# A change to a kernel

A Trainium2 kernel in Tile for eight cores. Each change is traced through the code before it is run; then its result is given, and at the end why.

## The inputs

From the reference program:

~~~python
kernel_name = 'mk_adj_preln_d1_adj_r2_b0ef6a'
_drawn_inputs = setup_float32
def setup_float32(seed: int=0):
    np.random.seed(seed)
    _w = jnp.asarray
    def _rec_inputs():
        import jax
        import jax.numpy as jnp
        _gk = jax.random.key(0)
        x = 7.22e-05 + 1 * jax.random.normal(jax.random.fold_in(_gk, 1), (8, 1024, 512), jnp.float32)
        _a = jax.random.bernoulli(jax.random.fold_in(_gk, 2), 0.0078125, (8, 1024, 1024))
        _a = jnp.logical_or(_a, jnp.swapaxes(_a, -1, -2))
        _a = jnp.logical_or(_a, jnp.eye(1024, dtype=bool))
        _af = _a.astype(jnp.float32)
        _af = _af * jax.random.uniform(jax.random.fold_in(_gk, 3), (8, 1024, 1024), jnp.float32, 0.05, 4.42607)
        adj = _af
        return (x, adj)
    x, adj = _rec_inputs()
    def _L0_gnn_setup():
        import jax, jax.numpy as jnp
        import numpy as np
        NUM_HEADS = 16
        key = jax.random.key(0)
        ks = jax.random.split(key, 7)
        B, N, D = (16, 256, 512)
        return {'x': jax.random.normal(ks[0], (B, N, D), dtype=jnp.float32), 'spatial_encoding': jax.random.normal(ks[1], (B, N, N), dtype=jnp.float32), 'edge_encoding': jax.random.normal(ks[2], (B, N, N), dtype=jnp.float32), 'Wq': jax.random.normal(ks[3], (D, D), dtype=jnp.float32) * D ** (-0.5), 'Wk': jax.random.normal(ks[4], (D, D), dtype=jnp.float32) * D ** (-0.5), 'Wv': jax.random.normal(ks[5], (D, D), dtype=jnp.float32) * D ** (-0.5), 'Wo': jax.random.normal(ks[6], (D, D), dtype=jnp.float32) * D ** (-0.5)}
    _L0_gnn_all = _L0_gnn_setup()
    _L0_gnn_in = {k: v for k, v in _L0_gnn_all.items() if k in ('Wq', 'Wk', 'Wv', 'Wo')}
    del _L0_gnn_all
    return {'x': x, 'adj': adj, 'L0_gnn_Wq': _L0_gnn_in['Wq'], 'L0_gnn_Wk': _L0_gnn_in['Wk'], 'L0_gnn_Wv': _L0_gnn_in['Wv'], 'L0_gnn_Wo': _L0_gnn_in['Wo']}
def setup_float32(seed=0):
    import zlib
    import numpy as np
    out = dict(_drawn_inputs(seed))
    spreads = {}
    factors = {'L0_gnn_Wq': 3.005, 'L0_gnn_Wk': 2.957}
    for name, (base, spread) in spreads.items():
        noise = np.random.default_rng([zlib.crc32(name.encode()), seed]).standard_normal(out[name].shape)
        drawn = base * np.exp(spread * noise) if base else spread * noise
        out[name] = jnp.asarray(drawn.astype(out[name].dtype))
    for name, factor in factors.items():
        out[name] = (out[name] * factor).astype(out[name].dtype)
    return out
def setup_inputs():
    return {k: jnp.asarray(v).astype(jnp.bfloat16) for k, v in setup_float32(0).items()}
~~~

## The kernel

This version passes the check below.

~~~python
import concourse.bass as bass
import concourse.tile as tile
from concourse import mybir
from concourse.masks import make_identity
BF = mybir.dt.bfloat16
F32 = mybir.dt.float32
ALU = mybir.AluOpType
ACTF = mybir.ActivationFunctionType
AX = mybir.AxisListType
def input_shard_spec():
    core = ("core_a", "core_b", "hbm")
    return {"x": (core, None, None), "adj": (core, None, None)}
def kernel(tc, ins, outs):
    nc = tc.nc
    out = outs[0]
    x = ins["x"][0]
    adj = ins["adj"][0]
    Wq, Wk, Wv, Wo = (ins["L0_gnn_W" + c] for c in "qkvo")
    SCALE = 512.0 ** -0.5
    NCH, CW = 4, 256
    groups = [list(range(8))]
    with (
        tc.sbuf_pool(name="const", bufs=1) as cp,
        tc.sbuf_pool(name="work", bufs=2) as wp,
        tc.sbuf_pool(name="pbuf", bufs=10) as pp,
        tc.psum_pool(name="ring", bufs=3) as ring,
        tc.psum_pool(name="misc", bufs=2) as misc,
    ):
        ident = cp.tile([128, 128], BF, name="ident")
        make_identity(nc, ident[:])
        x_sb = cp.tile([128, 8, 512], BF, name="x_sb")
        w_sb = {n: cp.tile([128, 4, 512], BF, name="w_" + n) for n in "qkvo"}
        adj_sb = cp.tile([128, 8, 1024], BF, name="adj_sb")
        xr = x.rearrange("(b p) d -> p b d", p=128)
        adjr = adj.rearrange("(b p) m -> p b m", p=128)
        wr = {n: w[:, :].rearrange("(b p) k -> p b k", p=128) for n, w in zip("qkvo", (Wq, Wk, Wv, Wo))}
        for b in range(0, 8, 2):
            nc.sync.dma_start(out=x_sb[:, b:b + 2, :], in_=xr[:, b:b + 2, :])
        for n in "qk":
            nc.scalar.dma_start(out=w_sb[n][:, 0, :], in_=wr[n][:, 0, :])
        nc.scalar.dma_start(out=adj_sb[:, 0:2, :], in_=adjr[:, 0:2, :])
        nc.sync.dma_start(out=w_sb["v"][:], in_=wr["v"])
        for n in "qk":
            nc.sync.dma_start(out=w_sb[n][:, 1:4, :], in_=wr[n][:, 1:4, :])
        for c in range(1, 4):
            nc.sync.dma_start(out=adj_sb[:, 2 * c:2 * c + 2, :], in_=adjr[:, 2 * c:2 * c + 2, :])
        nc.sync.dma_start(out=w_sb["o"][:], in_=wr["o"])
        hT = cp.tile([128, 4, 1024], BF, name="hT")
        wT = {n: cp.tile([128, 4, 4, 128], BF, name="wT_" + n) for n in "qk"}
        wvT = cp.tile([128, 4, 512], BF, name="wvT")
        woT = cp.tile([128, 4, 512], BF, name="woT")
        qT = cp.tile([128, 4, 1024], BF, name="qT")
        kT = cp.tile([128, 4, 1024], BF, name="kT")
        v_sb = cp.tile([128, 8, 16, 33], BF, name="v_sb")
        nc.gpsimd.memset(v_sb[:], 1.0)
        def w_transpose(n, dblk, eng):
            ps = misc.tile([128, 4, 128], BF, name="ps", tag="misc")
            for kb in range(4):
                nc.tensor.transpose(ps[:, kb, :], w_sb[n][:, dblk, kb * 128:(kb + 1) * 128], ident[:])
            eng(wT[n][:, dblk], ps[:])
        def wv_transpose(eng):
            for db in range(4):
                ps = misc.tile([128, 4, 128], BF, name="ps", tag="misc")
                for kb in range(4):
                    nc.tensor.transpose(ps[:, kb, :], w_sb["v"][:, db, kb * 128:(kb + 1) * 128], ident[:])
                eng(wvT[:, :, db * 128:(db + 1) * 128], ps[:])
        def wo_transpose(eng):
            for jb in range(4):
                ps = misc.tile([128, 4, 128], BF, name="ps", tag="misc")
                for db in range(4):
                    nc.tensor.transpose(ps[:, db, :], w_sb["o"][:, jb, db * 128:(db + 1) * 128], ident[:])
                eng(woT[:, :, jb * 128:(jb + 1) * 128], ps[:])
        E = [None] * NCH
        def make_E(c):
            e = wp.tile([128, 8, CW], BF, name="E", tag="E")
            for half in range(2):
                ps = misc.tile([128, 4, CW], BF, name="ps", tag="misc")
                for mb in range(4):
                    m = half * 4 + mb
                    for nb in range(2):
                        nc.tensor.transpose(
                            ps[:, mb, nb * 128:(nb + 1) * 128],
                            adj_sb[:, 2 * c + nb, m * 128:(m + 1) * 128], ident[:])
                nc.scalar.activation(e[:, half * 4:half * 4 + 4, :], ps[:], ACTF.Exp, scale=2.0)
            E[c] = e
        def qk_proj(g, pool, tag):
            for dst, n, sc in ((qT, "q", SCALE), (kT, "k", None)):
                for half in range(2):
                    ps = pool.tile([128, 512], F32, name="ps", tag=tag)
                    for kb in range(4):
                        nc.tensor.matmul(ps[:], lhsT=wT[n][:, g, kb, :],
                                         rhs=hT[:, kb, half * 512:(half + 1) * 512],
                                         start=kb == 0, stop=kb == 3)
                    d = dst[:, g, half * 512:(half + 1) * 512]
                    if sc is None:
                        nc.vector.tensor_copy(d, ps[:])
                    else:
                        nc.vector.tensor_scalar_mul(d, ps[:], sc)
        def v_proj(m):
            ps = misc.tile([128, 512], F32, name="ps", tag="misc")
            for kb in range(4):
                nc.tensor.matmul(ps[:], lhsT=hT[:, kb, m * 128:(m + 1) * 128], rhs=wvT[:, kb, :],
                                 start=kb == 0, stop=kb == 3)
            nc.vector.tensor_copy(v_sb[:, m, :, 0:32], ps[:].rearrange("p (h d) -> p h d", d=32))
        make_w = nc.scalar.copy
        w_transpose("q", 0, make_w)
        w_transpose("k", 0, make_w)
        for hb in range(2):
            st = wp.tile([128, 4, 6], F32, name="st")
            mv = wp.tile([128, 4, 2], F32, name="mv")
            for b in range(4):
                nc.vector.bn_stats(st[:, b, :], x_sb[:, hb * 4 + b, :])
                nc.vector.bn_aggr(mv[:, b, :], st[:, b, :])
            ve = wp.tile([128, 4], F32, name="ve")
            nc.vector.tensor_scalar_add(ve[:], mv[:, :, 1], 1e-5)
            lnv = wp.tile([128, 4], F32, name="lnv")
            nc.scalar.activation(lnv[:], ve[:], ACTF.Ln)
            rstd = wp.tile([128, 4], F32, name="rstd")
            nc.scalar.activation(rstd[:], lnv[:], ACTF.Exp, scale=-0.5)
            for b in range(4):
                blk = hb * 4 + b
                hn = wp.tile([128, 512], BF, name="hn")
                nc.vector.tensor_scalar(hn[:], x_sb[:, blk, :], mv[:, b, 0:1], rstd[:, b:b + 1],
                                        op0=ALU.subtract, op1=ALU.mult)
                ps = misc.tile([128, 4, 128], BF, name="ps", tag="misc")
                for kb in range(4):
                    nc.tensor.transpose(ps[:, kb, :], hn[:, kb * 128:(kb + 1) * 128], ident[:])
                nc.vector.tensor_scalar_max(hT[:, :, blk * 128:(blk + 1) * 128], ps[:], 0.0)
        make_E(0)
        qk_proj(0, misc, "misc")
        every = [None] * NCH
        o_n = [None] * NCH
        oT = [None] * NCH
        def pv_unit(c, g, P):
            acc = misc.tile([128, 4, 2, 33], F32, name="acc", tag="misc")
            first = True
            for h in range(4):
                for nb in range(2):
                    for m in range(8):
                        nc.tensor.matmul(acc[:, h, nb, :],
                                         lhsT=P[m // 2][:, h, m % 2, nb * 128:(nb + 1) * 128],
                                         rhs=v_sb[:, m, 4 * g + h, :],
                                         start=first, stop=m == 7, skip_group_check=True)
                        first = False
            rc = wp.tile([128, 4, 2, 1], F32, name="rc")
            nc.vector.reciprocal(rc[:], acc[:, :, :, 32:33])
            on = wp.tile([128, 2, 4, 32], BF, name="on")
            nc.vector.tensor_tensor(on[:].rearrange("p nb h d -> p h nb d"), acc[:, :, :, 0:32],
                                    rc[:].broadcast_to([128, 4, 2, 32]), op=ALU.mult)
            ps = misc.tile([128, 2, 128], BF, name="ps", tag="misc")
            for nb in range(2):
                nc.tensor.transpose(ps[:, nb, :], on[:, nb].rearrange("p h d -> p (h d)"), ident[:])
            if g == 0:
                oT[c] = wp.tile([128, 4, 2, 128], BF, name="oT", tag="oT")
            nc.vector.tensor_copy(oT[c][:, g], ps[:])
        def out_unit(c):
            mine = wp.tile([128, 2, 512], BF, name="mine", tag="mine")
            for nb in range(2):
                ps = misc.tile([128, 512], F32, name="ps", tag="misc")
                for g in range(4):
                    nc.tensor.matmul(ps[:], lhsT=oT[c][:, g, nb, :], rhs=woT[:, g, :],
                                     start=g == 0, stop=g == 3)
                nc.vector.tensor_tensor(mine[:, nb, :], ps[:], x_sb[:, 2 * c + nb, :], op=ALU.add)
            ev = wp.tile([128, 8, 1024], BF, name="every", tag="every")
            with tc.collective(replica_groups=groups, shared_outs=[ev[:]], sems=1) as cc:
                inc = cc.remote_dma_broadcast_einops(ev[:], mine[:].rearrange("p a b -> p (a b)"),
                                                     remote_sem=cc.sems[0],
                                                     repeat="R p f -> S p R f")
                cc.wait_inc(cc.sems[0], inc, acquire=[ev[:]])
            for nb in range(2):
                n0 = c * CW + nb * 128
                nc.sync.dma_start(out=out[:, n0:n0 + 128, :].rearrange("r p d -> p r d"),
                                  in_=ev[:].rearrange("p r (a d) -> p r a d", a=2)[:, :, nb, :])
        prev = None
        for c in range(NCH):
            for g in range(4):
                P = []
                for mp in range(4):
                    ex = pp.tile([128, 4, 2, CW], BF, name="ex", tag="ex")
                    for hp in range(2):
                        sc = ring.tile([128, 2, 2, CW], F32, name="sc", tag="sc")
                        for mi in range(2):
                            m = 2 * mp + mi
                            for hh in range(2):
                                h = 2 * hp + hh
                                nc.tensor.matmul(sc[:, hh, mi, :],
                                                 lhsT=kT[32 * h:32 * h + 32, g, m * 128:(m + 1) * 128],
                                                 rhs=qT[32 * h:32 * h + 32, g, c * CW:(c + 1) * CW],
                                                 start=True, stop=True, skip_group_check=True)
                        nc.scalar.activation(ex[:, 2 * hp:2 * hp + 2], sc[:], ACTF.Exp)
                    nc.vector.tensor_tensor(
                        ex[:], ex[:],
                        E[c][:, 2 * mp:2 * mp + 2, :].unsqueeze(1).broadcast_to([128, 4, 2, CW]),
                        op=ALU.mult)
                    P.append(ex)
                if c == 0 and g == 0:
                    wv_transpose(nc.vector.tensor_copy)
                    for m in range(8):
                        v_proj(m)
                if c == 0 and g < 3:
                    w_transpose("q", g + 1, nc.vector.tensor_copy)
                    w_transpose("k", g + 1, nc.vector.tensor_copy)
                    qk_proj(g + 1, misc, "misc")
                if c == 0 and g == 3:
                    wo_transpose(nc.vector.tensor_copy)
                if g == 2 and c < NCH - 1:
                    make_E(c + 1)
                if prev is not None:
                    pv_unit(*prev)
                    if prev[1] == 3:
                        out_unit(prev[0])
                prev = (c, g, P)
        pv_unit(*prev)
        out_unit(NCH - 1)
~~~

## The check

Each version is built for the chip and then run in the instruction-level simulator with its race detector on. The run must end, and the outputs must be finite and agree with the reference within bounds. A version can fail by a data race, a semaphore race, a deadlock, NaN or inf, wrong values, a read of memory that it has not written, or a refusal by the build. The simulator fills memory that was never written with NaN and refuses most reads of bytes that still belong to an earlier tile. Tile gives a tile its slot at its first write; tiles of one tag take their slots in the order in which the code first writes them, while other ready work may be reordered; a deadlock over slots is found when the kernel is built.

## Change 1, to the kernel above

~~~diff
--- before.py
+++ after.py
@@ -1,3 +1,4 @@
+from collections import deque
 import concourse.bass as bass
 import concourse.tile as tile
 from concourse import mybir
@@ -6,10 +7,10 @@
 F32 = mybir.dt.float32
 ALU = mybir.AluOpType
 ACTF = mybir.ActivationFunctionType
-AX = mybir.AxisListType
 def input_shard_spec():
     core = ("core_a", "core_b", "hbm")
     return {"x": (core, None, None), "adj": (core, None, None)}
+WIDTHS = [256, 256, 256, 128, 128]
 def kernel(tc, ins, outs):
     nc = tc.nc
     out = outs[0]
@@ -17,34 +18,42 @@
     adj = ins["adj"][0]
     Wq, Wk, Wv, Wo = (ins["L0_gnn_W" + c] for c in "qkvo")
     SCALE = 512.0 ** -0.5
-    NCH, CW = 4, 256
     groups = [list(range(8))]
+    starts = [sum(WIDTHS[:i]) for i in range(len(WIDTHS))]
+    NCH = len(WIDTHS)
     with (
         tc.sbuf_pool(name="const", bufs=1) as cp,
         tc.sbuf_pool(name="work", bufs=2) as wp,
-        tc.sbuf_pool(name="pbuf", bufs=10) as pp,
+        tc.sbuf_pool(name="pbuf", bufs=15) as pp,
         tc.psum_pool(name="ring", bufs=3) as ring,
         tc.psum_pool(name="misc", bufs=2) as misc,
     ):
-        ident = cp.tile([128, 128], BF, name="ident")
-        make_identity(nc, ident[:])
+        nc.scalar.preload_act_table_set("natural_log_exp_and_others")
         x_sb = cp.tile([128, 8, 512], BF, name="x_sb")
         w_sb = {n: cp.tile([128, 4, 512], BF, name="w_" + n) for n in "qkvo"}
         adj_sb = cp.tile([128, 8, 1024], BF, name="adj_sb")
         xr = x.rearrange("(b p) d -> p b d", p=128)
         adjr = adj.rearrange("(b p) m -> p b m", p=128)
         wr = {n: w[:, :].rearrange("(b p) k -> p b k", p=128) for n, w in zip("qkvo", (Wq, Wk, Wv, Wo))}
-        for b in range(0, 8, 2):
-            nc.sync.dma_start(out=x_sb[:, b:b + 2, :], in_=xr[:, b:b + 2, :])
-        for n in "qk":
-            nc.scalar.dma_start(out=w_sb[n][:, 0, :], in_=wr[n][:, 0, :])
-        nc.scalar.dma_start(out=adj_sb[:, 0:2, :], in_=adjr[:, 0:2, :])
+        nc.sync.dma_start(out=x_sb[:, 0:2, :], in_=xr[:, 0:2, :])
+        nc.scalar.dma_start(out=w_sb["k"][:, 0, :], in_=wr["k"][:, 0, :])
+        nc.sync.dma_start(out=x_sb[:, 2:4, :], in_=xr[:, 2:4, :])
+        nc.scalar.dma_start(out=w_sb["q"][:, 0, :], in_=wr["q"][:, 0, :])
+        nc.sync.dma_start(out=adj_sb[:, 0:2, :], in_=adjr[:, 0:2, :])
+        nc.sync.dma_start(out=x_sb[:, 4:6, :], in_=xr[:, 4:6, :])
+        nc.sync.dma_start(out=x_sb[:, 6:8, :], in_=xr[:, 6:8, :])
+        for n in "kq":
+            nc.sync.dma_start(out=w_sb[n][:, 1:4, :], in_=wr[n][:, 1:4, :])
         nc.sync.dma_start(out=w_sb["v"][:], in_=wr["v"])
-        for n in "qk":
-            nc.sync.dma_start(out=w_sb[n][:, 1:4, :], in_=wr[n][:, 1:4, :])
         for c in range(1, 4):
             nc.sync.dma_start(out=adj_sb[:, 2 * c:2 * c + 2, :], in_=adjr[:, 2 * c:2 * c + 2, :])
         nc.sync.dma_start(out=w_sb["o"][:], in_=wr["o"])
+        ident = cp.tile([128, 128], BF, name="ident")
+        make_identity(nc, ident[:])
+        epst = cp.tile([128, 1], F32, name="epst")
+        nc.vector.memset(epst[:], 1e-5)
+        warm = cp.tile([128, 512], BF, name="warm")
+        nc.vector.memset(warm[:], 0.0)
         hT = cp.tile([128, 4, 1024], BF, name="hT")
         wT = {n: cp.tile([128, 4, 4, 128], BF, name="wT_" + n) for n in "qk"}
         wvT = cp.tile([128, 4, 512], BF, name="wvT")
@@ -53,162 +62,228 @@
         kT = cp.tile([128, 4, 1024], BF, name="kT")
         v_sb = cp.tile([128, 8, 16, 33], BF, name="v_sb")
         nc.gpsimd.memset(v_sb[:], 1.0)
+        wps = ring.tile([128, 512], F32, name="wps", tag="sc")
+        for i in range(10):
+            nc.tensor.matmul(wps[:], lhsT=warm[:, 0:128], rhs=warm[:], start=True, stop=True)
         def w_transpose(n, dblk, eng):
             ps = misc.tile([128, 4, 128], BF, name="ps", tag="misc")
             for kb in range(4):
                 nc.tensor.transpose(ps[:, kb, :], w_sb[n][:, dblk, kb * 128:(kb + 1) * 128], ident[:])
             eng(wT[n][:, dblk], ps[:])
-        def wv_transpose(eng):
+        def wv_transpose(db):
+            ps = misc.tile([128, 4, 128], BF, name="ps", tag="misc")
+            for kb in range(4):
+                nc.tensor.transpose(ps[:, kb, :], w_sb["v"][:, db, kb * 128:(kb + 1) * 128], ident[:])
+            nc.vector.tensor_copy(wvT[:, :, db * 128:(db + 1) * 128], ps[:])
+        def wo_transpose(jb):
+            ps = misc.tile([128, 4, 128], BF, name="ps", tag="misc")
             for db in range(4):
-                ps = misc.tile([128, 4, 128], BF, name="ps", tag="misc")
-                for kb in range(4):
-                    nc.tensor.transpose(ps[:, kb, :], w_sb["v"][:, db, kb * 128:(kb + 1) * 128], ident[:])
-                eng(wvT[:, :, db * 128:(db + 1) * 128], ps[:])
-        def wo_transpose(eng):
-            for jb in range(4):
-                ps = misc.tile([128, 4, 128], BF, name="ps", tag="misc")
-                for db in range(4):
-                    nc.tensor.transpose(ps[:, db, :], w_sb["o"][:, jb, db * 128:(db + 1) * 128], ident[:])
-                eng(woT[:, :, jb * 128:(jb + 1) * 128], ps[:])
+                nc.tensor.transpose(ps[:, db, :], w_sb["o"][:, jb, db * 128:(db + 1) * 128], ident[:])
+            nc.vector.tensor_copy(woT[:, :, jb * 128:(jb + 1) * 128], ps[:])
         E = [None] * NCH
         def make_E(c):
-            e = wp.tile([128, 8, CW], BF, name="E", tag="E")
-            for half in range(2):
-                ps = misc.tile([128, 4, CW], BF, name="ps", tag="misc")
-                for mb in range(4):
-                    m = half * 4 + mb
-                    for nb in range(2):
-                        nc.tensor.transpose(
-                            ps[:, mb, nb * 128:(nb + 1) * 128],
-                            adj_sb[:, 2 * c + nb, m * 128:(m + 1) * 128], ident[:])
-                nc.scalar.activation(e[:, half * 4:half * 4 + 4, :], ps[:], ACTF.Exp, scale=2.0)
+            w = WIDTHS[c]
+            e = wp.tile([128, 8, w], BF, name="E", tag="E")
+            ps = ring.tile([128, 8, w], BF, name="eps", tag="sc")
+            for m in range(8):
+                for nb in range(w // 128):
+                    nc.tensor.transpose(ps[:, m, nb * 128:(nb + 1) * 128],
+                                        adj_sb[:, starts[c] // 128 + nb, m * 128:(m + 1) * 128], ident[:])
+            nc.scalar.activation(e[:], ps[:], ACTF.Exp, scale=2.0)
             E[c] = e
-        def qk_proj(g, pool, tag):
-            for dst, n, sc in ((qT, "q", SCALE), (kT, "k", None)):
-                for half in range(2):
-                    ps = pool.tile([128, 512], F32, name="ps", tag=tag)
-                    for kb in range(4):
-                        nc.tensor.matmul(ps[:], lhsT=wT[n][:, g, kb, :],
-                                         rhs=hT[:, kb, half * 512:(half + 1) * 512],
-                                         start=kb == 0, stop=kb == 3)
-                    d = dst[:, g, half * 512:(half + 1) * 512]
-                    if sc is None:
-                        nc.vector.tensor_copy(d, ps[:])
-                    else:
-                        nc.vector.tensor_scalar_mul(d, ps[:], sc)
+        def k_proj(g, c0, w, eng):
+            ps = misc.tile([128, w], F32, name="ps", tag="misc")
+            for kb in range(4):
+                nc.tensor.matmul(ps[:], lhsT=wT["k"][:, g, kb, :], rhs=hT[:, kb, c0:c0 + w],
+                                 start=kb == 0, stop=kb == 3)
+            eng(kT[:, g, c0:c0 + w], ps[:])
+        def q_proj(g, c0, w):
+            ps = misc.tile([128, w], F32, name="ps", tag="misc")
+            for kb in range(4):
+                nc.tensor.matmul(ps[:], lhsT=wT["q"][:, g, kb, :], rhs=hT[:, kb, c0:c0 + w],
+                                 start=kb == 0, stop=kb == 3)
+            nc.vector.tensor_scalar_mul(qT[:, g, c0:c0 + w], ps[:], SCALE)
         def v_proj(m):
             ps = misc.tile([128, 512], F32, name="ps", tag="misc")
             for kb in range(4):
                 nc.tensor.matmul(ps[:], lhsT=hT[:, kb, m * 128:(m + 1) * 128], rhs=wvT[:, kb, :],
                                  start=kb == 0, stop=kb == 3)
             nc.vector.tensor_copy(v_sb[:, m, :, 0:32], ps[:].rearrange("p (h d) -> p h d", d=32))
-        make_w = nc.scalar.copy
-        w_transpose("q", 0, make_w)
-        w_transpose("k", 0, make_w)
-        for hb in range(2):
-            st = wp.tile([128, 4, 6], F32, name="st")
-            mv = wp.tile([128, 4, 2], F32, name="mv")
-            for b in range(4):
-                nc.vector.bn_stats(st[:, b, :], x_sb[:, hb * 4 + b, :])
+        def ln_pair(bp):
+            st = wp.tile([128, 2, 6], F32, name="st")
+            mv = wp.tile([128, 2, 2], F32, name="mv")
+            for b in range(2):
+                nc.vector.bn_stats(st[:, b, :], x_sb[:, 2 * bp + b, :])
+            for b in range(2):
                 nc.vector.bn_aggr(mv[:, b, :], st[:, b, :])
-            ve = wp.tile([128, 4], F32, name="ve")
-            nc.vector.tensor_scalar_add(ve[:], mv[:, :, 1], 1e-5)
-            lnv = wp.tile([128, 4], F32, name="lnv")
-            nc.scalar.activation(lnv[:], ve[:], ACTF.Ln)
-            rstd = wp.tile([128, 4], F32, name="rstd")
+            lnv = wp.tile([128, 2], F32, name="lnv")
+            nc.scalar.activation(lnv[:], mv[:, :, 1], ACTF.Ln, bias=epst[:])
+            rstd = wp.tile([128, 2], F32, name="rstd")
             nc.scalar.activation(rstd[:], lnv[:], ACTF.Exp, scale=-0.5)
-            for b in range(4):
-                blk = hb * 4 + b
+            ps = misc.tile([128, 4, 256], BF, name="ps", tag="misc")
+            for b in range(2):
                 hn = wp.tile([128, 512], BF, name="hn")
-                nc.vector.tensor_scalar(hn[:], x_sb[:, blk, :], mv[:, b, 0:1], rstd[:, b:b + 1],
+                nc.vector.tensor_scalar(hn[:], x_sb[:, 2 * bp + b, :], mv[:, b, 0:1], rstd[:, b:b + 1],
                                         op0=ALU.subtract, op1=ALU.mult)
-                ps = misc.tile([128, 4, 128], BF, name="ps", tag="misc")
                 for kb in range(4):
-                    nc.tensor.transpose(ps[:, kb, :], hn[:, kb * 128:(kb + 1) * 128], ident[:])
-                nc.vector.tensor_scalar_max(hT[:, :, blk * 128:(blk + 1) * 128], ps[:], 0.0)
-        make_E(0)
-        qk_proj(0, misc, "misc")
-        every = [None] * NCH
-        o_n = [None] * NCH
+                    nc.tensor.transpose(ps[:, kb, b * 128:(b + 1) * 128], hn[:, kb * 128:(kb + 1) * 128], ident[:])
+            nc.scalar.activation(hT[:, :, bp * 256:(bp + 1) * 256], ps[:], ACTF.Relu)
         oT = [None] * NCH
-        def pv_unit(c, g, P):
-            acc = misc.tile([128, 4, 2, 33], F32, name="acc", tag="misc")
-            first = True
+        class PV:
+            def __init__(self, c, g, P):
+                self.c, self.g, self.P, self.first = c, g, P, True
+                self.nbk = WIDTHS[c] // 128
+                self.mpb = 512 // WIDTHS[c]
+            def mm(self, hs, ms):
+                if self.first:
+                    self.acc = misc.tile([128, 4, self.nbk, 33], F32, name="acc", tag="misc")
+                for h in hs:
+                    for nb in range(self.nbk):
+                        for m in ms:
+                            nc.tensor.matmul(self.acc[:, h, nb, :],
+                                             lhsT=self.P[m // self.mpb][:, h, m % self.mpb, nb * 128:(nb + 1) * 128],
+                                             rhs=v_sb[:, m, 4 * self.g + h, :],
+                                             start=self.first, stop=m == 7, skip_group_check=True)
+                            self.first = False
+            def fin(self):
+                c, g, acc, nbk = self.c, self.g, self.acc, self.nbk
+                rc = wp.tile([128, 4, nbk, 1], F32, name="rc")
+                nc.vector.reciprocal(rc[:], acc[:, :, :, 32:33])
+                on = wp.tile([128, nbk, 4, 32], BF, name="on")
+                nc.vector.tensor_tensor(on[:].rearrange("p nb h d -> p h nb d"), acc[:, :, :, 0:32],
+                                        rc[:].broadcast_to([128, 4, nbk, 32]), op=ALU.mult)
+                ps = misc.tile([128, nbk, 128], BF, name="ps", tag="misc")
+                for nb in range(nbk):
+                    nc.tensor.transpose(ps[:, nb, :], on[:, nb].rearrange("p h d -> p (h d)"), ident[:])
+                if g == 0:
+                    oT[c] = wp.tile([128, 4, nbk, 128], BF, name="oT", tag="oT")
+                nc.vector.tensor_copy(oT[c][:, g], ps[:])
+        outps = {}
+        def out_mm(c, nb, gs):
+            if 0 in gs:
+                outps[c, nb] = misc.tile([128, 512], F32, name="ops", tag="misc")
+            for g in gs:
+                nc.tensor.matmul(outps[c, nb][:], lhsT=oT[c][:, g, nb, :], rhs=woT[:, g, :],
+                                 start=g == 0, stop=g == 3)
+        mine = {}
+        def out_fin(c, nb):
+            if nb == 0:
+                mine[c] = wp.tile([128, WIDTHS[c] // 128, 512], BF, name="mine", tag="mine")
+            nc.vector.tensor_tensor(mine[c][:, nb, :], outps[c, nb][:], x_sb[:, starts[c] // 128 + nb, :], op=ALU.add)
+        def send(c):
+            nbk = WIDTHS[c] // 128
+            ev = wp.tile([128, 8, nbk * 512], BF, name="every", tag="every")
+            with tc.collective(replica_groups=groups, shared_outs=[ev[:]], sems=1) as cc:
+                inc = cc.remote_dma_broadcast_einops(ev[:], mine[c][:].rearrange("p a b -> p (a b)"),
+                                                     remote_sem=cc.sems[0], repeat="R p f -> S p R f")
+                cc.wait_inc(cc.sems[0], inc, acquire=[ev[:]])
+            for nb in range(nbk):
+                n0 = starts[c] + nb * 128
+                nc.sync.dma_start(out=out[:, n0:n0 + 128, :].rearrange("r p d -> p r d"),
+                                  in_=ev[:].rearrange("p r (a d) -> p r a d", a=nbk)[:, :, nb, :])
+        bg = deque()
+        done = set()
+        def add(cost, fn, tag=None):
+            bg.append((cost, fn, tag))
+        def run_bg(budget):
+            while bg and budget > 0:
+                cost, fn, tag = bg.popleft()
+                fn()
+                done.add(tag)
+                budget -= cost
+            return budget
+        def force(tag):
+            while tag not in done:
+                cost, fn, t = bg.popleft()
+                fn()
+                done.add(t)
+        def add_out(c):
+            for nb in range(WIDTHS[c] // 128):
+                add(1.0, lambda nb=nb: (out_mm(c, nb, range(4)), out_fin(c, nb)))
+            add(0.0, lambda: send(c))
+        def add_pv(pv):
             for h in range(4):
-                for nb in range(2):
-                    for m in range(8):
-                        nc.tensor.matmul(acc[:, h, nb, :],
-                                         lhsT=P[m // 2][:, h, m % 2, nb * 128:(nb + 1) * 128],
-                                         rhs=v_sb[:, m, 4 * g + h, :],
-                                         start=first, stop=m == 7, skip_group_check=True)
-                        first = False
-            rc = wp.tile([128, 4, 2, 1], F32, name="rc")
-            nc.vector.reciprocal(rc[:], acc[:, :, :, 32:33])
-            on = wp.tile([128, 2, 4, 32], BF, name="on")
-            nc.vector.tensor_tensor(on[:].rearrange("p nb h d -> p h nb d"), acc[:, :, :, 0:32],
-                                    rc[:].broadcast_to([128, 4, 2, 32]), op=ALU.mult)
-            ps = misc.tile([128, 2, 128], BF, name="ps", tag="misc")
-            for nb in range(2):
-                nc.tensor.transpose(ps[:, nb, :], on[:, nb].rearrange("p h d -> p (h d)"), ident[:])
-            if g == 0:
-                oT[c] = wp.tile([128, 4, 2, 128], BF, name="oT", tag="oT")
-            nc.vector.tensor_copy(oT[c][:, g], ps[:])
-        def out_unit(c):
-            mine = wp.tile([128, 2, 512], BF, name="mine", tag="mine")
-            for nb in range(2):
-                ps = misc.tile([128, 512], F32, name="ps", tag="misc")
-                for g in range(4):
-                    nc.tensor.matmul(ps[:], lhsT=oT[c][:, g, nb, :], rhs=woT[:, g, :],
-                                     start=g == 0, stop=g == 3)
-                nc.vector.tensor_tensor(mine[:, nb, :], ps[:], x_sb[:, 2 * c + nb, :], op=ALU.add)
-            ev = wp.tile([128, 8, 1024], BF, name="every", tag="every")
-            with tc.collective(replica_groups=groups, shared_outs=[ev[:]], sems=1) as cc:
-                inc = cc.remote_dma_broadcast_einops(ev[:], mine[:].rearrange("p a b -> p (a b)"),
-                                                     remote_sem=cc.sems[0],
-                                                     repeat="R p f -> S p R f")
-                cc.wait_inc(cc.sems[0], inc, acquire=[ev[:]])
-            for nb in range(2):
-                n0 = c * CW + nb * 128
-                nc.sync.dma_start(out=out[:, n0:n0 + 128, :].rearrange("r p d -> p r d"),
-                                  in_=ev[:].rearrange("p r (a d) -> p r a d", a=2)[:, :, nb, :])
-        prev = None
+                add(0.22 * pv.nbk, lambda h=h: pv.mm([h], range(8)))
+            add(0.3, pv.fin)
+            if pv.g == 3:
+                add_out(pv.c)
+        carry = 0.0
+        cpy = nc.vector.tensor_copy
+        w_transpose("k", 0, nc.scalar.copy)
+        w_transpose("q", 0, nc.scalar.copy)
+        for g in range(1, 4):
+            add(0.3, lambda g=g: w_transpose("k", g, cpy))
+            add(0.3, lambda g=g: w_transpose("q", g, cpy))
+            add(1.05, lambda g=g: k_proj(g, 0, 512, cpy))
+            add(1.05, lambda g=g: k_proj(g, 512, 512, cpy))
+            add(0.5, lambda g=g: q_proj(g, 0, WIDTHS[0]), ("q", 0, g))
+            if g == 1:
+                for db in range(4):
+                    add(0.3, lambda db=db: wv_transpose(db))
+            for m in range(3 * (g - 1), min(8, 3 * g)):
+                add(1.05, lambda m=m: v_proj(m))
+        for jb in range(4):
+            add(0.3, lambda jb=jb: wo_transpose(jb))
         for c in range(NCH):
+            w = WIDTHS[c]
+            mpb = 512 // w
+            last_c = c == NCH - 1
             for g in range(4):
+                last = last_c and g == 3
+                if c + g > 0:
+                    force(("q", c, g))
+                if g == 1 and not last_c:
+                    add(1.0, lambda c=c: make_E(c + 1), ("E", c + 1))
+                if g == 2 and not last_c:
+                    for gg in range(4):
+                        add(0.25 * WIDTHS[c + 1] / 128,
+                            lambda c=c, gg=gg: q_proj(gg, starts[c + 1], WIDTHS[c + 1]), ("q", c + 1, gg))
+                if g == 0 and c > 0:
+                    force(("E", c))
                 P = []
-                for mp in range(4):
-                    ex = pp.tile([128, 4, 2, CW], BF, name="ex", tag="ex")
+                pv = PV(c, g, P)
+                if last:
+                    while bg:
+                        run_bg(100)
+                    out_mm(c, 0, [0, 1, 2])
+                for mp in range(8 // mpb):
+                    if c == 0 and g == 0:
+                        ln_pair(mp)
+                        k_proj(0, mp * 256, 256, nc.vector.tensor_copy)
+                        if mp == 0:
+                            q_proj(0, 0, WIDTHS[0])
+                            make_E(0)
+                    ex = pp.tile([128, 4, mpb, w], BF, name="ex", tag="ex")
                     for hp in range(2):
-                        sc = ring.tile([128, 2, 2, CW], F32, name="sc", tag="sc")
-                        for mi in range(2):
-                            m = 2 * mp + mi
+                        sc = ring.tile([128, 2, mpb, w], F32, name="sc", tag="sc")
+                        for mi in range(mpb):
+                            m = mpb * mp + mi
                             for hh in range(2):
                                 h = 2 * hp + hh
                                 nc.tensor.matmul(sc[:, hh, mi, :],
                                                  lhsT=kT[32 * h:32 * h + 32, g, m * 128:(m + 1) * 128],
-                                                 rhs=qT[32 * h:32 * h + 32, g, c * CW:(c + 1) * CW],
+                                                 rhs=qT[32 * h:32 * h + 32, g, starts[c]:starts[c] + w],
                                                  start=True, stop=True, skip_group_check=True)
                         nc.scalar.activation(ex[:, 2 * hp:2 * hp + 2], sc[:], ACTF.Exp)
-                    nc.vector.tensor_tensor(
-                        ex[:], ex[:],
-                        E[c][:, 2 * mp:2 * mp + 2, :].unsqueeze(1).broadcast_to([128, 4, 2, CW]),
-                        op=ALU.mult)
+                        if last:
+                            nc.vector.tensor_tensor(
+                                ex[:, 2 * hp:2 * hp + 2], ex[:, 2 * hp:2 * hp + 2],
+                                E[c][:, mpb * mp:mpb * (mp + 1), :].unsqueeze(1).broadcast_to([128, 2, mpb, w]),
+                                op=ALU.mult)
+                    if not last:
+                        nc.vector.tensor_tensor(
+                            ex[:], ex[:],
+                            E[c][:, mpb * mp:mpb * (mp + 1), :].unsqueeze(1).broadcast_to([128, 4, mpb, w]),
+                            op=ALU.mult)
                     P.append(ex)
-                if c == 0 and g == 0:
-                    wv_transpose(nc.vector.tensor_copy)
-                    for m in range(8):
-                        v_proj(m)
-                if c == 0 and g < 3:
-                    w_transpose("q", g + 1, nc.vector.tensor_copy)
-                    w_transpose("k", g + 1, nc.vector.tensor_copy)
-                    qk_proj(g + 1, misc, "misc")
-                if c == 0 and g == 3:
-                    wo_transpose(nc.vector.tensor_copy)
-                if g == 2 and c < NCH - 1:
-                    make_E(c + 1)
-                if prev is not None:
-                    pv_unit(*prev)
-                    if prev[1] == 3:
-                        out_unit(prev[0])
-                prev = (c, g, P)
-        pv_unit(*prev)
-        out_unit(NCH - 1)
+                    if last:
+                        pv.mm(range(4), range(mp * mpb, (mp + 1) * mpb))
+                    else:
+                        carry = run_bg(carry + 1.3)
+                        carry = min(carry, 0.0)
+                if not last:
+                    add_pv(pv)
+        pv.fin()
+        out_mm(NCH - 1, 0, [3])
+        out_fin(NCH - 1, 0)
+        send(NCH - 1)
~~~

### Trace

1. The diff in order:
- Imports `deque`, drops `AX`, adds `WIDTHS = [256, 256, 256, 128, 128]` and `starts`.
- `pbuf` goes from 10 to 15 slots.
- The activation table set is preloaded. Input loads are reordered, still into `x_sb`, `w_sb` and `adj_sb`.
- New const tiles `epst` and `warm`. Ten warm-up matmuls write `wps` in the ring tag `sc`.
- `wv_transpose` and `wo_transpose` become per-block. `make_E` moves to tag `sc` with one [128, 8, w] bf16 tile.
- `qk_proj` splits into `k_proj` and `q_proj` over column ranges of `qT` and `kT`.
- The layer norm becomes `ln_pair(bp)`, writing 256 columns of `hT` per call through a ScalarE Relu.
- The PV work becomes class `PV`. The output splits into `out_mm`, `out_fin` and `send`.
- A queue `bg` with `run_bg`, `force`, `add_out` and `add_pv` interleaves the work. The main loop calls `ln_pair(mp)` inside chunk 0, group 0.

2. PSUM. An `sc` tile is 2*2*256*4 = 4096 bytes, two banks; at w=128 it is 2*4*128*4 = 4096 as well. `eps` is 8*256*2 = 4096. Three slots take six banks. The largest `misc` tile is [128,4,256] bf16 = 2048 bytes, one bank; two slots take two. The total is eight of eight, so it fits. Each `sc[:, hh, mi, :]` slice at w=256 is 1 KiB and stays in one bank.

3. SBUF, per partition. Const: 8192 + 16384 + 16384 + 256 + 32 + 1024 + 8192 + 8192 + 8192 + 16384 + 8448 = 91680. `pbuf`: 15*4096 = 61440. Work, doubled: E 8192, hn 2048, on 1024, oT 4096, mine 4096, every 32768, small ones about 384, giving 52608. The total is 205728. The Trainium skill's SBUF page leaves about 208 KiB = 212992, so about 7 KiB remain.

4. New operands. `nc.scalar.activation(lnv[:], mv[:, :, 1], ACTF.Ln, bias=epst[:])` takes a [128,1] bias written by the DVE memset. The Relu reads bf16 PSUM and writes SBUF, legal for ScalarE, since reads of PSUM may have any dtype. `warm` is set before the warm-up matmuls read it. These close.

5. Last group: do the open accumulations disturb each other? `out_mm(c, 0, [0, 1, 2])` holds one `misc` slot and `acc` the other, in separate banks, so the start of `acc` clears only its own bits. `if self.first:` allocates `acc` once, and only the first matmul has `start`. With m in 0..3 then 4..7, the second pass adds where bits are set. In `fin`, `ps` needs a slot; `acc` has had its last reader when `on` is finished, and the transposes into `ps` need `on`. No slot cycle appears there.

6. `ex` slots. Chunk 0 writes 16 `ex` tiles against 15 slots. Could the sixteenth precede the readers of the first in the code? The costs ahead of PV group 0 are 7.55 + 6.35 + 5.3 + 1.2 = 20.4. At step 16 the queue has only reached about 20.1, so the sixteenth tile is written before group 0's PV matmuls in the code. Those matmuls need `v_sb`, early `ex` tiles and `misc` slots, none dependent on tile 16. They are ready work that may be placed ahead of the blocked exp, so no cycle follows.

7. Queue tags. `force(("q", c, g))` runs for c+g > 0. Tags ("q",0,1..3) are queued at the start, and ("q",c+1,gg) at g == 2 of the previous chunk. ("E",c+1) is queued at g == 1. No `force` runs the deque dry.

8. Who writes `hT` before each queued projection reads it? The only writer is `nc.scalar.activation(hT[:, :, bp * 256:(bp + 1) * 256], ps[:], ACTF.Relu)`. It is called once per `mp` in chunk 0, group 0. The foreground reader `k_proj(0, mp * 256, 256, ...)` follows its own `ln_pair(mp)` and touches only those columns. `q_proj(0, 0, WIDTHS[0])` at mp 0 reads columns 0..255. The foreground is covered.

9. The background readers, run by hand. The head of `bg` is: 0.3 w_transpose k1, 0.3 w_transpose q1, 1.05 `k_proj(1, 0, 512)`, 1.05 `k_proj(1, 512, 512)`, 0.5 q_proj. After mp=0, `carry = run_bg(carry + 1.3)` runs with budget 1.3. The first item leaves 1.0 and the second 0.7. The test `while bg and budget > 0` holds, so `k_proj(1, 0, 512)` is issued, leaving -0.35. It reads `hT[:, kb, 0:512]`. At this point only `ln_pair(0)` has been issued, covering 0..255. Columns 256..511 have no earlier writer.

10. Does something gate it? The `run_bg` call sits in the `else` of `if last:`, with no condition on c or g. The lambda binds `g` and reads no readiness tag. Before the queue, nothing fills `hT`: no memset touches it.

11. Next trip, mp=1: `ln_pair(1)` writes 256..511, then budget is -0.35 + 1.3 = 0.95. `k_proj(1, 512, 512)` is issued and reads columns 512..1023, written only by `ln_pair(2)` and `ln_pair(3)` at mp=2 and 3. Again unwritten. The later `v_proj(0)` at mp=3 comes after all four pairs and is sound.

12. Could scheduling put the writes first? Dependencies follow the traced order, so the later Relu write to the same bytes is ordered after the read as write-after-read. The projection must therefore consume the unwritten bytes. Its output goes to `kT[:, 1, 0:512]`, which is never recomputed and feeds group 1's scores.

13. Later trips: from c=0, g=1 onward all of `hT` is written, so `q_proj` for later chunks is sound. `x_sb` residual rows `starts[c] // 128 + nb` run 0..7, and the `n0` ranges tile 0..1023.

14. Weighing. The fault in steps 9 and 11 is certain on every schedule and is met in the first steps of chunk 0: a matmul reads `hT` columns nobody has written. The fill of unwritten memory is NaN, so the same fault could be reported as NaN in `kT`, but the cause is the unwritten read. The forecast is a failure by reading never-written memory.

Verdict before the run: it reads memory that it has not written, or goes out of bounds (chance of passing: 4 in 100).

### Result

The version read memory that it had not written, or went out of bounds.

~~~text
concourse.bass_interp.WorkerFailure: Worker process crashed during simulation: 1 (exit code 1), 2 (exit code 1), 3 (exit code 1), 4 (exit code 1), 5 (exit code 1), 6 (exit code 1), 7 (exit code 1), 8 (exit code 1)
Worker 1 raised RuntimeError: Attempt to read data for sbuf tensor hT_139 (id: 15) accessed memory that's partially uninitialized
(The other workers' errors are in this exception's `raised`, and on stderr.)
~~~

## Trying a fix

Steps 9 and 11 already found this fault. The message's partially uninitialized `hT_139` is the tile `hT`: `k_proj(1, 0, 512)` leaves the queue at mp=0, when `ln_pair(0)` has written only columns 0..255. Workers 1 to 8 run the same code.

~~~diff
--- before.py
+++ after.py
@@ -279,5 +279,5 @@
                     if last:
                         pv.mm(range(4), range(mp * mpb, (mp + 1) * mpb))
-                    else:
+                    elif c + g > 0 or mp == 3:
                         carry = run_bg(carry + 1.3)
                         carry = min(carry, 0.0)
~~~

The queue first runs after `ln_pair(3)`, so every queued `k_proj`, `q_proj` and `v_proj` finds all 1024 columns of `hT` written. The `force` calls make up the held work: about 20.4 of cost is passed within step 16, so group 0's PV matmuls still come just after the sixteenth `ex` tile. No memory is added. The remaining risk is a slot deadlock over 15 `ex` tiles or the two `misc` slots, or another fault hidden so far. Chance of passing: 85 in 100.

The patched version passed the check.

The pass confirms that the gate lets every queued projection follow all four `ln_pair` calls, and the feared slot deadlock did not appear; the patched version was not run on a chip. It cures the fault, but it also holds the queued `w_transpose` calls, which read no `hT`, and skips the first three drains altogether. A readiness tag on the `hT` readers would mend it more narrowly.

## Why change 1 failed

The rule comes from the check's text and the message: a matmul's read of SBUF bytes never written is refused. Tile keeps the traced order of conflicting accesses, so a later write cannot supply an earlier read. The kernel before the change filled `hT` in its `hb` loop before any projection.

On a chip. The matmuls would use leftover SBUF bytes, and the code never recomputes `kT[:, 1, ...]`, so group 1 scores would be wrong in every chunk (not run).

The trace in hindsight. The forecast was right. Steps 9 and 10 decided it, and step 12 supplied why scheduling cannot rescue the read. The recount agrees on the 205728 bytes, the queue cost of 20.4 and the roughly 20.1 issued before the sixteenth `ex` tile.

Step 6 rested on the scheduler placing PV work ahead of a blocked exp. The failing version reached the simulator, so its build had found no deadlock over slots; that does not show which order the scheduler chose. In the patched version the sixteenth `ex` tile is again written before group 0's PV matmuls in the code: although it skips three drains, its `force` calls bring the queue to 20.4 by then, just short of them. It builds and ends, so the 15 slots raise no deadlock there. Its pass also settles the space total, the PSUM layout and the queue tags. Step 14's NaN alternative did not occur.

To carry over. When setup work moves into a cost-budgeted queue that is drained inside the loop producing its input, run the budget by hand for the first trips and compare each popped item's column range with the columns already written. A check of the foreground calls alone does not cover the queued ones.
